# A change to a kernel

A Trainium2 kernel in raw Bass. Each change is traced through the code before it is run; then its result is given, and at the end why.

## The inputs

From the reference program:

~~~python
kernel_name = 'mk_audio_tower_d2_tok_audfeat768_r4_840298'
~~~

The reference program's inputs, by name, type and shape:

~~~text
x: float32 [64, 90, 375]
L0_tok_W: float32 [192, 1440]
L0_tok_b: float32 [192]
L0_attn_W_qkv: float32 [192, 576]
L0_attn_b_qkv: float32 [576]
L0_attn_W_out: float32 [192, 192]
L0_attn_b_out: float32 [192]
L0_ffn_gate_w: float32 [8, 192]
L0_ffn_w13: float32 [8, 1024, 192]
L0_ffn_w2: float32 [8, 192, 512]
L0_ffn_norm_w: float32 [8, 192]
L1_attn_norm_w: float32 [4, 192]
L1_attn_norm_b: float32 [4, 192]
L1_attn_in_proj_w: float32 [4, 768, 192]
L1_attn_conv_w: float32 [4, 384, 4]
L1_attn_conv_b: float32 [4, 384]
L1_attn_x_proj_w: float32 [4, 44, 384]
L1_attn_dt_proj_w: float32 [4, 384, 12]
L1_attn_dt_proj_b: float32 [4, 384]
L1_attn_A_log: float32 [4, 384, 16]
L1_attn_D_skip: float32 [4, 384]
L1_attn_out_proj_w: float32 [4, 192, 384]
L1_attn_norm_f_w: float32 [192]
L1_attn_norm_f_b: float32 [192]
L1_ffn_Wg: float32 [8, 192]
L1_ffn_bg: float32 [8]
L1_ffn_W1: float32 [8, 192, 768]
L1_ffn_b1: float32 [8, 768]
L1_ffn_W2: float32 [8, 768, 192]
L1_ffn_b2: float32 [8, 192]
~~~

## The kernel

This version passes the check below. Parts that the changes do not touch are left out, as marked.

~~~python
from contextlib import ExitStack
import numpy as np
import concourse.bass as bass
from concourse import mybir
ALU = mybir.AluOpType
ACT = mybir.ActivationFunctionType
AX = mybir.AxisListType
F32 = mybir.dt.float32
BF16 = mybir.dt.bfloat16
U32 = mybir.dt.uint32
SEQS, CHANNELS, SAMPLES, PATCH = 64, 90, 375, 16
T = SAMPLES // PATCH
N = SEQS * T
CHANNEL_ROWS = -(-CHANNELS // 32) * 32
D = 192
DH = D // 2
CB = 16
CT = CB * T
NC = N // CT
GB = 4
# ... lines 21 to 26 stand in the diff
H0 = 512
H1 = 768
CAP = -(-5 * 2 * N // (4 * E))
LAYERS, DI, DS, DCONV, DTR = 4, 384, 16, 4, 12
DT3 = DI // 128
TAPS = DCONV - 1
SP = CAP // 4
TS = 128
NT = (2 * N + E * (TS - 1)) // TS
# ... lines 36 to 53 left out
class Norm:
    def __init__(self, nc, sb, sem, name, consts, mean_bank, var_bank, rep_bank):
        self.nc, self.consts = nc, consts
# ... lines 57 to 59 left out
        self.inv = sb(name + "_inv", [GT, GC])
# ... lines 61 to 63 left out
        self.summed = sem(name + "_summed")
# ... lines 65 to 68 left out
        self.scaled = sem(name + "_scaled")
# ... lines 70 to 73 left out
    def pe_square(self, pe, n, sq):
# ... lines 75 to 79 left out
        mm.then_inc(self.summed, 1)
# ... lines 81 to 90 left out
    def act_square(self, act, n, sq, xc):
        act.wait_ge(self.centred, n + 1)
        act.activation(sq, xc, ACT.Square).then_inc(self.squared, 1)
    def dve_eps(self, dve, n):
        dve.wait_ge(self.summed, n + 1)
        dve.tensor_scalar(self.ve[:], self.var_bank[0:GT, 0:GC], 1.0, LN_EPS,
                          ALU.mult, ALU.add).then_inc(self.eps_added, 1)
# ... lines 98 to 100 left out
    def dve_invert(self, dve, n):
        dve.wait_ge(self.rooted, n + 1)
        dve.reciprocal(self.inv[:], self.std[:]).then_inc(self.inverted, 1)
# ... lines 104 to 109 left out
def whole_norm(sb, sem, name, banks, consts, src, xc, sq, dst):
    ve = sb(name + "_var_eps", [GT, NG])
    std = sb(name + "_std", [GT, NG])
    inv = sb(name + "_inv", [GT, NG])
    meaned, centred, squared = sem(name + "_meaned"), sem(name + "_centred"), sem(name + "_squared")
    summed, eps_added, rooted = sem(name + "_summed"), sem(name + "_eps_added"), sem(name + "_rooted")
    inverted, spread, scaled = sem(name + "_inverted"), sem(name + "_spread"), sem(name + "_scaled")
# ... lines 117 to 153 left out
def embed(nc, banks, stream, x, tok_w, tok_b, consts, const_srcs, cleared):
    with ExitStack() as ctx:
        sb = lambda name, shape, dt=F32: ctx.enter_context(nc.sbuf_tensor(name, shape, dt))
        sem = ctx.enter_context(Semaphores(nc))
# ... lines 158 to 174 left out
        summed = [sem(f"patch_half{k}_summed") for k in range(2)]
# ... lines 176 to 198 left out
        def _(dve):
            for c in range(NC):
# ... lines 201 to 206 left out
                for q in range(K):
                    for p in range(q * WP, (q + 1) * WP):
                        last = dve.tensor_copy(patches[c % 2][0:CHANNELS, p], signal[:, p])
# ... lines 210 to 234 left out
        def _(act):
            act.wait_ge(b_landed, 16)
            for c in range(NC):
                for k in range(2):
                    act.wait_ge(summed[k], c + 1)
                    act.activation(stream[:, k, c * CT:(c + 1) * CT], banks[k][0:DH, 0:CT], ACT.Identity,
                                   bias=b[:, k:k + 1]).then_inc(stored[k], 1)
def attention(nc, banks, stream, consts, qk_w, qk_b, v_w, v_b, out_w, out_b, rope):
    with ExitStack() as ctx:
        sb = lambda name, shape, dt=F32: ctx.enter_context(nc.sbuf_tensor(name, shape, dt))
        sem = ctx.enter_context(Semaphores(nc))
# ... lines 246 to 253 left out
        sq = sb("at_sq", [DH, 2, N])
        xn = sb("at_xn", [DH, 2, N])
# ... lines 256 to 264 left out
        ex = sb("exps", [GT, 2, 4, GT])
# ... lines 266 to 270 left out
        on_pe, on_dve, on_act, scaled = whole_norm(sb, sem, "at", banks, consts, stream, xc, sq, xn)
# ... lines 272 to 276 left out
        turned = sem("qk_rotated")
# ... lines 278 to 401 left out
        def store_context(act, c, g):
            act.wait_ge(ctx_turned, GC * c + g + 1)
            act.activation(cx[:, :, g * GT:(g + 1) * GT], banks[7][0:DH, 0:2 * GT].rearrange("p (k t) -> p k t", k=2),
                           ACT.Copy).then_inc(ctx_stored, 1)
        @block.scalar
        def _(act):
            on_act(act)
            act.wait_ge(landed, 16 * 7)
            act.wait_ge(scaled, NC)
            with act.Fori(0, NC) as c:
                act.wait_ge(v_summed, GC * c + 1)
                act.activation(xl[:], chunk(xn, c), ACT.Copy).then_inc(copied, 1)
                for j in range(J):
                    act.wait_ge(projected, J * c + j + 1)
                    if j >= 2:
                        act.wait_ge(turned, J * c + j - 1)
                        act.wait_ge(cos_done, J * c + j - 1)
                    act.activation(biased_t[:, j % 2], banks[j % 2][:, 0:CT], ACT.Identity, bias=bqk[:, j:j + 1]).then_inc(biased, 1)
                for u in range(U + 4):
                    if u < U:
# ... lines 422 to 424 left out
                        act.activation(ex[:, u % 2], sx[:, u % 2], ACT.Exp).then_inc(exped, 1)
                    if 1 <= u <= U:
# ... lines 427 to 430 left out
                        act.activation(pt[:, v % 2].rearrange("p a b -> p (a b)"), banks[2 + v % 2][0:GT, 0:4 * GT], ACT.Copy).then_inc(exps_stored, 1)
# ... lines 432 to 434 left out
        def _(dve):
# ... lines 436 to 439 left out
            with dve.Fori(0, NC) as c:
                dve.wait_ge(mixed, U * c + 1)
                for j in range(J):
                    b = j % 2
                    dve.wait_ge(turned, J * c + j + 1)
                    dve.tensor_tensor(t2[:, b], banks[2 + b][:, 0:CT], cos_sin[:, 1], ALU.mult).then_inc(sin_done, 1)
                    dve.wait_ge(sin_done, J * c + j + 1)
                    dve.wait_ge(cos_done, J * c + j + 1)
                    if j < QT:
                        for i in range(4):
                            q = slice(32 * i, 32 * i + 32)
                            last = dve.tensor_tensor(qm[q, 4 * j + i], t1[q, b], t2[q, b], ALU.add)
                    else:
                        last = dve.tensor_tensor(kt[:, j - QT], t1[:, b], t2[:, b], ALU.add)
                    last.then_inc(roped, 1)
                for g in range(GC):
                    dve.wait_ge(v_summed, GC * c + g + 2)
                    dve.tensor_tensor(va[:, g, :, 0:HD], banks[4 + g][0:GT, 0:D].rearrange("p (h d) -> p h d", h=HEADS),
                                      bv[:].rearrange("p (h d) -> p h d", h=HEADS), ALU.add).then_inc(v_stored, 1)
                def norm_context(g):
                    dve.wait_ge(mixed, U * c + QT * (g + 1) + 1)
                    heads = banks[6][0:GT, 0:HEADS * (HD + 1)].rearrange("p (h d) -> p h d", h=HEADS)
                    dve.reciprocal(rec[:].unsqueeze(2), heads[:, :, HD:HD + 1]).then_inc(inverted, 1)
                    dve.wait_ge(inverted, GC * c + g + 1)
                    if g >= 1:
                        dve.wait_ge(ctx_turned, GC * c + g)
                    dve.tensor_tensor(cn[:], heads[:, :, 0:HD], rec[:].unsqueeze(2).broadcast_to([GT, HEADS, HD]),
                                      ALU.mult).then_inc(normed, 1)
                for u in range(U):
# ... lines 469 to 472 left out
                    dve.scalar_tensor_tensor(sm[:, b], banks[b][0:GT, 0:4 * GT].rearrange("p (i t) -> p i t", i=4), HD ** -0.5,
                                             consts["mask"][:].unsqueeze(1).broadcast_to([GT, 4, GT]),
                                             ALU.mult, ALU.add).then_inc(masked, 1)
                    dve.wait_ge(masked, U * c + u + 1)
                    dve.tensor_reduce(mx[:, b], sm[:, b], AX.X, ALU.max).then_inc(maxed, 1)
                    if u >= 5 and (u - 5) % QT == 0:
                        norm_context((u - 5) // QT)
                for g in range((U - 1 - 5) // QT + 1, GC):
                    norm_context(g)
                for m in range(2):
# ... lines 483 to 529 stand in the diff
        chosen_ready = sem("chosen_ready")
# ... lines 531 to 536 stand in the diff
        eps_added = sem("row_eps_added")
        rooted = sem("rows_rooted")
        scaled = sem("rows_scaled")
# ... lines 540 to 546 stand in the diff
            sp.dma_start(gw[:], gate_w).then_inc(landed, 16)
            if gate_b is not None:
                sp.dma_start(gb[:], gate_b).then_inc(landed, 16)
        all_landed = 16 if gate_b is None else 32
# ... lines 551 to 589 stand in the diff
        def _(dve):
            steps = [0]
            def then(instruction):
# ... lines 593 to 640 stand in the diff
                while shift < E:
                    dve.tensor_copy(upto[1 - u][:, 0:shift], upto[u][:, 0:shift])
                    then(dve.tensor_tensor(upto[1 - u][:, shift:E], upto[u][:, shift:E], upto[u][:, 0:E - shift], ALU.add))
                    shift, u = 2 * shift, 1 - u
                dve.tensor_tensor(past_e[:], upto[u][0:1].unsqueeze(1).broadcast_to([1, NT, E]),
                                  consts["counting"][0:1].unsqueeze(2).broadcast_to([1, NT, E]), ALU.is_le)
                then(dve.tensor_tensor(need[:], upto[u][:], need[:], ALU.subtract))
                dve.tensor_reduce(tile_f[:], past_e[:], AX.X, ALU.add)
                then(dve.tensor_scalar(base[:], need[:], float(TS), None, ALU.mult))
# ... lines 650 to 656 stand in the diff
                    dve.tensor_tensor(picked[1][k][:], kept[:], is_k[k][:], ALU.mult)
                last = dve.tensor_tensor(picked[2][k][:], sel[:], is_k[k][:], ALU.mult)
            then(last)
            for k in range(2):
                dve.tensor_reduce(slot_k[:, :, k], picked[0][k][:], AX.X, ALU.add)
                if gated:
                    dve.tensor_reduce(kept_k[:, :, k], picked[1][k][:], AX.X, ALU.add)
                last = dve.tensor_reduce(exp_k[:, :, k], picked[2][k][:], AX.X, ALU.add)
            then(last)
            if gated:
                then(dve.tensor_tensor(past[:], slot_k[:], consts["own_rows"][:], ALU.subtract))
                then(dve.tensor_tensor(past[:], past[:], kept_k[:], ALU.mult))
                dve.tensor_tensor(target_f[:], past[:], consts["own_rows"][:], ALU.add)
                then(dve.tensor_tensor(source_f[:], slot_k[:], kept_k[:], ALU.mult))
                then(dve.tensor_copy(target[:], target_f[:]))
                dve.tensor_copy(r["source"][:], source_f[:])
                then(dve.tensor_tensor(exp_k[:], exp_k[:], kept_k[:], ALU.mult))
# ... lines 674 to 680 stand in the diff
                then(dve.tensor_reduce(ms[:], sq[:], AX.X, ALU.add))
                dve.tensor_scalar(ms[:], ms[:], 4.0 / D, RMS_EPS, ALU.mult, ALU.add).then_inc(eps_added, 1)
# ... lines 683 to 705 stand in the diff
    with ExitStack() as ctx:
        sb = lambda name, shape, dt=F32: ctx.enter_context(nc.sbuf_tensor(f"moe0_{name}", shape, dt))
        sem = ctx.enter_context(Semaphores(nc, "moe0_"))
        wi = [sb(f"expert_in{u}", [DH, 2, 2 * H0]) for u in range(2)]
        wo = [sb(f"expert_out{u}", [128, tiles, D]) for u in range(2)]
        nw = sb("expert_norms", [DH, E, 2])
        rows = [sb(f"slot_rows{u}", [SP, CG, D]) for u in range(2)]
# ... lines 713 to 719 left out
        turned, inputs_ready = sem("slots_turned"), sem("slot_inputs_ready")
# ... lines 721 to 723 left out
        written = [sem(f"results{u}_written") for u in range(2)]
# ... lines 725 to 729 left out
        def _(sp):
            sp.dma_start(nw[:], norm_w).then_inc(norms_landed, 16)
            for e in range(E):
# ... lines 733 to 735 left out
                sp.dma_start(rows[u][:], rows_of(slots, e)).then_inc(rows_landed[u], 16)
# ... lines 737 to 739 left out
        def _(pe):
            def turn(e):
                pe.wait_ge(rows_landed[e % 2], 16 * (e // 2 + 1))
                for k in range(2):
# ... lines 744 to 748 left out
                    mm.then_inc(turned, 1)
# ... lines 750 to 837 left out
def tiled_experts(nc, banks, consts, slots, results, tiles_of, w, weights_landed):
    tiles = H1 // 128
    with ExitStack() as ctx:
        sb = lambda name, shape, dt=F32: ctx.enter_context(nc.sbuf_tensor(f"moe1_{name}", shape, dt))
        sem = ctx.enter_context(Semaphores(nc, "moe1_"))
# ... lines 843 to 846 left out
        rows, xt = two("slot_rows", [TS, D]), two("slot_inputs", [DH, 2, TS])
        hid, ys = two("tile_hidden", [128, tiles, TS]), two("tile_results", [TS, D])
        rows_landed = [sem(f"slot_rows{u}_landed") for u in range(2)]
        turned, inputs_ready = sem("slots_turned"), sem("slot_inputs_ready")
# ... lines 851 to 853 left out
        written = [sem(f"results{u}_written") for u in range(2)]
        block = ctx.enter_context(nc.Block())
        FIRST = 4
# ... lines 857 to 914 left out
        def _(act):
            def inputs(t, u):
                act.wait_ge(turned, t + 1)
                act.activation(xt[u][:].rearrange("p k t -> p (k t)"), banks[4 + u][0:DH, 0:2 * TS], ACT.Copy).then_inc(inputs_ready, 1)
            def body(t, u, half):
                for part, hs in enumerate((range(FIRST), range(FIRST, tiles))):
# ... lines 921 to 923 left out
                    for h in hs:
                        last = act.activation(hid[u][:, h], banks[2 * u + part][:, h % FIRST * TS:(h % FIRST + 1) * TS], ACT.Gelu, bias=bi[u][:, h:h + 1])
                    last.then_inc(hid_ready, 1)
# ... lines 927 to 931 left out
        def _(dve):
# ... lines 933 to 935 left out
            def stage_in(t, u, e):
# ... lines 937 to 940 left out
                dve.tensor_scalar(wi[u][:].unsqueeze(1), w["in"][:, bass.ds(e, 1)], 1.0, None, ALU.mult).then_inc(in_staged, 1)
            def stage_out(t, u, e):
                if not (known(t) and t < 2):
                    dve.wait_ge(second_summed, t)
                dve.tensor_scalar(wo[u][:].unsqueeze(1), w["out"][:, bass.ds(e, 1)], 1.0, None, ALU.mult).then_inc(out_staged, 1)
            def keep(t, u, half):
                e = expert_of(t)
                dve.wait_ge(second_summed, t + 2)
                if not (known(t) and t < 2):
                    dve.wait_ge(written[u], 16 * half)
                dve.tensor_tensor(ys[u][:].unsqueeze(1), banks[6 + u][:, 0:D].unsqueeze(1), w["b_out"][:, bass.ds(e, 1)], ALU.add).then_inc(results_stored, 1)
# ... lines 952 to 962 left out
            stage_out(0, 0, e)
            over_tiles(dve, body)
            keep(NT - 1, (NT - 1) % 2, (NT - 1) // 2)
def combine(nc, tag, banks, consts, stream, r, results, out=None):
# ... lines 967 to 974 stand in the diff
        written = sem("out_written")
# ... lines 976 to 996 stand in the diff
                        dve.wait_ge(step, steps)
                last.then_inc(combined, 1)
# ... lines 999 to 1024 stand in the diff
        sem = ctx.enter_context(Semaphores(nc))
        in_p = sb("layer_in", [DH, 2 * 2 * DI + 4])
        in_w = in_p[:, 0:4 * DI].rearrange("p (k e) -> p k e", k=2)
        norm_w, norm_b = in_p[:, 4 * DI:4 * DI + 2], in_p[:, 4 * DI + 2:4 * DI + 4]
# ... lines 1029 to 1039 left out
        sq = sb("ss_sq", [DH, 2, CT])
        xn = sb("ss_xn", [DH, 2, CT])
# ... lines 1042 to 1056 left out
        DEEP = 4
# ... lines 1058 to 1100 left out
        gated = sem("y_gated_ready")
# ... lines 1102 to 1136 left out
        def _(pe):
# ... lines 1138 to 1230 left out
            last = NC * LAYERS - 1
# ... lines 1232 to 1235 left out
        def _(act):
# ... lines 1237 to 1240 left out
            def affine(n, l):
# ... lines 1242 to 1244 left out
                for k in range(2):
                    last = act.activation(un[:, k], xn[:, k], ACT.Identity, bias=norm_b[:, k:k + 1], scale=norm_w[:, k:k + 1])
# ... lines 1247 to 1258 left out
            def first_tap(n, d):
# ... lines 1260 to 1262 left out
                act.activation(conv[:, d].rearrange("p (b t) -> p b t", t=T), padded[:, d, :, 0:T], ACT.Identity,
                               bias=conv_b[:, d:d + 1], scale=conv_w[:, d, 0:1]).then_inc(tap0, 1)
# ... lines 1265 to 1312 left out
            def states(n, l, c):
# ... lines 1314 to 1319 left out
                for s in range(DS):
# ... lines 1321 to 1324 left out
                    for d in range(DT3):
                        last = act.activation(da[:, s % DEEP, d, :, 1:], dt[:, c % 2, d].rearrange("p (b t) -> p b t", t=T)[:, :, 1:],
# ... lines 1327 to 1338 left out
        def _(dve):
# ... lines 1340 to 1351 left out
            def split_bc(n, c):
# ... lines 1353 to 1355 left out
                summed = banks[6][0:2 * DS, 0:CT]
# ... lines 1357 to 1403 left out
            def add_mixed(n, c):
                dve.wait_ge(out_summed, n + 2)
                for k in range(2):
                    last = dve.tensor_tensor(resid[:, k, c * CT:(c + 1) * CT], resid[:, k, c * CT:(c + 1) * CT],
                                             banks[6 + k][0:DH, 0:CT], ALU.add)
                last.then_inc(added, 1)
            def feed(n, c, s):
# ... lines 1411 to 1416 left out
                dve.tensor_tensor(dbx[:, s % DEEP].rearrange("p (d t) -> p d t", d=DT3), dtx[:, c % 2],
                                  banks[3 + s % 2][:, 0:CT].unsqueeze(1).broadcast_to([128, DT3, CT]), ALU.mult).then_inc(fed, 1)
            def states(n, l, c):
                for s in range(DS):
# ... lines 1421 to 1429 left out
                    dve.tensor_tensor_scan(hs[:, s % DEEP], da[:, s % DEEP].rearrange("p d b t -> p (d b t)"), dbx[:, s % DEEP], 0.0,
                                           ALU.mult, ALU.add).then_inc(scanned, 1)
# ... lines 1432 to 1442 left out
            last = NC * LAYERS - 1
# ... lines 1444 to 1446 left out
        def _(pool):
            def gate(n, c):
                pool.wait_ge(skipped, DT3 * (n + 1) + 1)
                pool.wait_ge(z_silued, n + 1)
                pool.tensor_tensor(yg[:], yg[:], zs[:, c % 2], ALU.mult).then_inc(gated, 1)
            def states(n, l, c):
                for s in range(DS):
# ... lines 1454 to 1458 left out
                    pool.tensor_tensor(prod[:, s % DEEP].rearrange("p (d t) -> p d t", d=DT3),
                                       hs[:, s % DEEP].rearrange("p (d t) -> p d t", d=DT3),
                                       cs[:, s % DEEP].unsqueeze(1).broadcast_to([128, DT3, CT]), ALU.mult).then_inc(produced, 1)
# ... lines 1462 to 1465 left out
def normalise_tokens(nc, tag, banks, consts, src, dst):
    with ExitStack() as ctx:
        sb = lambda name, shape, dt=F32: ctx.enter_context(nc.sbuf_tensor(f"{tag}_{name}", shape, dt))
        sem = ctx.enter_context(Semaphores(nc, tag + "_"))
        xc, sq = sb("nt_xc", [DH, 2, N]), sb("nt_sq", [DH, 2, N])
        on_pe, on_dve, on_act, _ = whole_norm(sb, sem, "nt", banks, consts, src, xc, sq, dst)
# ... lines 1472 to 1475 left out
def add_last_norm(nc, banks, consts, stream, resid, last_wb):
    with ExitStack() as ctx:
        sb = lambda name, shape, dt=F32: ctx.enter_context(nc.sbuf_tensor(name, shape, dt))
        sem = ctx.enter_context(Semaphores(nc))
        xc, sq, xn = sb("ln_xc", [DH, 2, N]), sb("ln_sq", [DH, 2, N]), sb("ln_xn", [DH, 2, N])
        wb = sb("ln_wb", [DH, 2, 2])
        wb_landed, affined = sem("last_wb_landed"), sem("last_affined")
        on_pe, on_dve, on_act, scaled = whole_norm(sb, sem, "ln", banks, consts, resid, xc, sq, xn)
# ... lines 1484 to 1490 left out
        def _(dve):
            on_dve(dve)
            dve.wait_ge(scaled, NC)
            dve.wait_ge(wb_landed, 16)
            for k in range(2):
                dve.tensor_scalar(xn[:, k], xn[:, k], wb[:, 0, k:k + 1], wb[:, 1, k:k + 1], ALU.mult, ALU.add).then_inc(affined, 1)
# ... lines 1497 to 1504 stand in the diff
    for h in range(4):
        for i in range(0, HD, 2):
            rotate[32 * h + i + 1, 32 * h + i] = -1.0
            rotate[32 * h + i, 32 * h + i + 1] = 1.0
    seq = np.arange(GT) // T
    freq = (1.0 / 10000.0 ** (np.arange(0, HD, 2, dtype=f) / f(HD))).astype(f)
    angle = np.arange(T, dtype=f)[:, None] * freq[None]
    angle = np.concatenate([angle, angle], -1).T
    rope = np.zeros((128, 2, CB, T), f)
    for h in range(4):
        rope[32 * h:32 * h + HD, 0] = np.cos(angle)[:, None]
        rope[32 * h:32 * h + HD, 1] = np.sin(angle)[:, None]
# ... lines 1517 to 1525 stand in the diff
        sb = lambda name, shape, dt=F32: ctx.enter_context(nc.sbuf_tensor(name, shape, dt))
        psum = ctx.enter_context(nc.psum_tensor("banks", [128, 8, 512], F32))
        banks = [psum[:, b] for b in range(8)]
        stream = sb("stream", [DH, 2, N])
        consts = {name: sb("const_" + name, shape, dt) for name, (shape, dt) in CONSTS.items()}
# ... lines 1531 to 1544 left out
            return show(stream[:])
        attention(nc, banks, stream, consts, a["qk_w"], a["qk_b"], a["v_w"], a["v_b"], a["attn_out_w"], a["attn_out_b"], a["rope"])
        if probe == "attn":
            return show(stream[:])
        with ExitStack() as inner:
# ... lines 1550 to 1556 stand in the diff
            combine(nc, "combine0", banks, consts, stream, r, results0)
        if probe == "moe0":
            return show(stream[:])
        with ExitStack() as inner:
            resid = inner.enter_context(nc.sbuf_tensor("resid", [DH, 2, N], F32))
# ... lines 1562 to 1566 left out
        with ExitStack() as inner:
            isb = lambda name, shape, dt=F32: inner.enter_context(nc.sbuf_tensor("moe1_" + name, shape, dt))
            xn = isb("x", [DH, 2, N])
# ... lines 1570 to 1573 left out
            weights_landed = inner.enter_context(nc.semaphore("moe1_weights_landed"))
            load_experts(nc, w, weights_landed, a["moe1_in"], a["moe1_b_in"], a["moe1_out"], a["moe1_b_out"])
            normalise_tokens(nc, "norm1", banks, consts, stream, xn)
            route(nc, "route1", banks, consts, stream, xn, a["gate1_w"], a["gate1_b"], r, slots1, tiles_of, None)
# ... lines 1578 to 1585 stand in the diff
    return w.reshape(n, 128, *w.shape[1:]).swapaxes(0, 1)
def laid_out(i):
    a, a["rope"] = constants()
    a["x"] = i["x"]
# ... lines 1590 to 1610 left out
    flat = lambda w: tiles(w, DT3).reshape(128, -1)
    a["ss_conv"] = np.stack([np.concatenate([flat(m["conv_w"][l]), flat(m["conv_b"][l]), flat(m["dt_proj_b"][l]), flat(x_w[l].T)], 1)
                             for l in range(LAYERS)])
    a["ss_dt_w"] = m["dt_proj_w"].transpose(0, 2, 1)
    a["ss_out"] = np.stack([np.concatenate([flat(m["D_skip"][l]), flat(m["out_proj_w"][l].T)], 1) for l in range(LAYERS)])
# ... lines 1616 to 1622 stand in the diff
    a["moe1_b_out"] = np.tile(i["L1_ffn_b2"], (TS, 1, 1))
    return {name: np.ascontiguousarray(v) for name, v in a.items()}
def kernel(**inputs):
    import concourse.bacc as bacc
# ... lines 1627 to 1634 left out
~~~

## The check

Each version is built for the chip and then run in the instruction-level simulator with its race detector on. The run must end, and the outputs must be finite and agree with the reference within bounds. A version can fail by a data race, a semaphore race, a deadlock, NaN or inf, wrong values, a read of memory that it has not written, or a refusal by the build. The simulator fills memory that was never written with NaN and refuses most reads of bytes that still belong to an earlier tile. The race detector takes semaphore waits and drains, with what follows from them, as order. Queue order serves between TensorE's matmuls and transposes, except in the row-tile case below; on another engine it does not order a compute instruction's write after an earlier compute instruction's read, whatever the distance. It also counts as data races, when nothing orders them, two engines on one PSUM bank and 32-partition quadrant, reads included; two matmuls from different row tiles of one tiling mode into one bank and quadrant; and two Pool instructions in which different Q7 cores both read or both write the same 16 partitions, the cores being counted from each operand's start partition. A wait on an engine's compute instruction covers its earlier compute instructions. Most reads of SBUF or PSUM bytes last written under another tensor's name are refused, padding included.

## Change 1, to the kernel above

~~~diff
--- before.py
+++ after.py
@@ -21,6 +21,9 @@
 GT = GB * T
 NG = N // GT
 GC = CT // GT
+RT = 128
+RG = -(-N // RT)
+RQ = 3
 HEADS, HD = 12, 16
 QT = 3
 E = 8
@@ -483,47 +486,51 @@
                     dve.wait_ge(out_summed, 2 * c + m + 1)
                     half = stream[:, m, bass.ds(c * CT, CT)]
                     dve.scalar_tensor_tensor(half, banks[4 + m][0:DH, 0:CT], bo[:, m:m + 1], half, ALU.add, ALU.add).then_inc(added, 1)
+def tokens(g):
+    return slice(g * RT, min(N, (g + 1) * RT))
+def size(g):
+    return tokens(g).stop - tokens(g).start
 def route(nc, tag, banks, consts, stream, xn, gate_w, gate_b, r, slots, tiles_of, capacity):
     with ExitStack() as ctx:
         sb = lambda name, shape, dt=F32: ctx.enter_context(nc.sbuf_tensor(f"{tag}_{name}", shape, dt))
         sem = ctx.enter_context(Semaphores(nc, tag + "_"))
         gw = sb("gate_w", [DH, 2, E])
-        gb = sb("gate_b", [GT, E])
-        lg = sb("logits", [GT, NG, E])
-        top = sb("top_values", [GT, NG, 8])
-        ti = sb("top_indices", [GT, NG, 8], U32)
-        tf = sb("top_indices_f", [GT, NG, 2])
-        is_k = [sb(f"is_expert{k}", [GT, NG, E]) for k in range(2)]
-        chosen = sb("chosen", [GT, NG, E])
-        less = sb("logits_less_max", [GT, NG, E])
-        ex = sb("logit_exps", [GT, NG, E])
-        sel = sb("chosen_exps", [GT, NG, E])
-        total = sb("exp_total", [GT, NG])
-        inv = sb("exp_total_inverse", [GT, NG])
-        pre = [sb(f"group_prefix{u}", [GT, NG, E]) for u in range(2)]
-        place = sb("place_in_expert", [GT, NG, E])
-        slot = sb("slot_in_expert", [GT, NG, E])
-        kept = sb("kept", [GT, NG, E])
-        picked = [[sb(f"{what}_of_expert{k}", [GT, NG, E]) for k in range(2)] for what in ("slot", "kept", "exp")]
-        slot_k = sb("slot_k", [GT, NG, 2])
-        kept_k = sb("kept_k", [GT, NG, 2])
-        exp_k = sb("exp_k", [GT, NG, 2])
-        past = sb("slot_less_own_row", [GT, NG, 2])
-        target_f = sb("target_f", [GT, NG, 2])
-        source_f = sb("source_f", [GT, NG, 2])
-        target = sb("scatter_rows", [GT, NG, 2], U32)
+        gb = sb("gate_b", [RT, E])
+        lg = sb("logits", [RT, RG, E])
+        top = sb("top_values", [RT, RG, 8])
+        ti = sb("top_indices", [RT, RG, 8], U32)
+        tf = sb("top_indices_f", [RT, RG, 2])
+        is_k = [sb(f"is_expert{k}", [RT, RG, E]) for k in range(2)]
+        chosen = sb("chosen", [RT, RG, E])
+        less = sb("logits_less_max", [RT, RG, E])
+        ex = sb("logit_exps", [RT, RG, E])
+        sel = sb("chosen_exps", [RT, RG, E])
+        total = sb("exp_total", [RT, RG])
+        inv = sb("exp_total_inverse", [RT, RG])
+        pre = [sb(f"group_prefix{u}", [RT, RG, E]) for u in range(2)]
+        place = sb("place_in_expert", [RT, RG, E])
+        slot = sb("slot_in_expert", [RT, RG, E])
+        kept = sb("kept", [RT, RG, E])
+        picked = [[sb(f"{what}_of_expert{k}", [RT, RG, E]) for k in range(2)] for what in ("slot", "kept", "exp")]
+        slot_k = sb("slot_k", [RT, RG, 2])
+        kept_k = sb("kept_k", [RT, RG, 2])
+        exp_k = sb("exp_k", [RT, RG, 2])
+        past = sb("slot_less_own_row", [RT, RG, 2])
+        target_f = sb("target_f", [RT, RG, 2])
+        source_f = sb("source_f", [RT, RG, 2])
+        target = sb("scatter_rows", [RT, RG, 2], U32)
         if capacity is None:
-            more = sb("tile_begun", [GT, E, NT])
-            need = sb("tiles_needed", [GT, E])
-            upto = [sb(f"tiles_upto{u}", [GT, E]) for u in range(2)]
-            base = sb("expert_base", [GT, E])
+            more = sb("tile_begun", [RT, E, NT])
+            need = sb("tiles_needed", [RT, E])
+            upto = [sb(f"tiles_upto{u}", [RT, E]) for u in range(2)]
+            base = sb("expert_base", [RT, E])
             past_e = sb("tile_past_expert", [1, NT, E])
             tile_f = sb("tile_expert_f", [1, NT])
         else:
-            sq = sb("row_squares", [GT, NG, D])
-            ms = sb("row_square_sum", [GT, NG])
-            root = sb("row_root", [GT, NG])
-            rinv = sb("row_root_inverse", [GT, NG])
+            sq = sb("row_squares", [RT, RG, D])
+            ms = sb("row_square_sum", [RT, RG])
+            root = sb("row_root", [RT, RG])
+            rinv = sb("row_root_inverse", [RT, RG])
         landed = sem("gate_landed")
         logits_summed = sem("logits_summed")
         step = sem("routing_step")
@@ -531,6 +538,7 @@
         counted = sem("chosen_counted")
         less_ready = sem("logits_less_max_ready")
         exped = sem("logits_exped")
+        pad_zeroed = sem("row_padding_zeroed")
         row_turned = sem("row_turned")
         row_stored = sem("row_stored")
         squared = sem("rows_squared")
@@ -540,7 +548,7 @@
         targets_ready = sem("targets_ready")
         scattered = sem("rows_scattered")
         block = ctx.enter_context(nc.Block())
-        last_of = lambda tile, k: tile[:, :, k:k + 1].broadcast_to([GT, NG, E])
+        last_of = lambda tile, k: tile[:, :, k:k + 1].broadcast_to([RT, RG, E])
         gated = capacity is not None
         @block.sync
         def _(sp):
@@ -551,39 +559,41 @@
         @block.tensor
         def _(pe):
             pe.wait_ge(landed, all_landed)
-            for g in range(NG):
+            for g in range(RG):
                 for k in range(2):
-                    mm = pe.matmul(banks[0][0:GT, g * E:(g + 1) * E], xn[:, k, g * GT:(g + 1) * GT], gw[:, k], start=(k == 0), stop=(k == 1))
+                    mm = pe.matmul(banks[0][0:size(g), g * E:(g + 1) * E], xn[:, k, tokens(g)], gw[:, k], start=(k == 0), stop=(k == 1))
             mm.then_inc(logits_summed, 1)
             def turn(n):
-                g = n % NG
+                g = n % RG
                 if n >= 4:
                     pe.wait_ge(row_stored, n - 3)
                 for k in range(2):
-                    mm = pe.transpose(banks[4 + n % 4][0:GT, k * DH:(k + 1) * DH], (xn if n < NG else stream)[:, k, g * GT:(g + 1) * GT],
+                    mm = pe.transpose(banks[4 + n % 4][0:size(g), k * DH:(k + 1) * DH], (xn if n < RG else stream)[:, k, tokens(g)],
                                       consts["ident"][0:DH, 0:DH])
                 mm.then_inc(row_turned, 1)
-            for n in range(NG):
+            for n in range(RG):
                 turn(n)
             pe.wait_ge(chosen_ready, 1)
             flat = chosen[:].rearrange("p g e -> p (g e)")
-            pe.matmul(banks[1][0:GT, 0:NG * E], consts["before"][:], flat, start=True, stop=True)
-            pe.matmul(banks[2][0:GT, 0:NG * E], consts["ones"][0:GT, 0:GT], flat, start=True, stop=True).then_inc(counted, 1)
-            for n in range(NG, 2 * NG):
+            pe.matmul(banks[1][0:RT, 0:RG * E], consts["before"][:], flat, start=True, stop=True)
+            pe.matmul(banks[2][0:RT, 0:RG * E], consts["ones"][0:RT, 0:RT], flat, start=True, stop=True).then_inc(counted, 1)
+            for n in range(RG, 2 * RG):
                 turn(n)
         @block.scalar
         def _(act):
-            for n in range(2 * NG):
+            for n in range(2 * RG):
                 act.wait_ge(row_turned, n + 1)
-                rows = r["x_rows"] if n < NG else r["stream_rows"]
-                act.activation(rows[:, n % NG], banks[4 + n % 4][0:GT, 0:D], ACT.Copy).then_inc(row_stored, 1)
+                rows = r["x_rows"] if n < RG else r["stream_rows"]
+                m = size(n % RG)
+                act.activation(rows[0:m, n % RG], banks[4 + n % 4][0:m, 0:D], ACT.Copy).then_inc(row_stored, 1)
                 if n == 7:
                     act.wait_ge(less_ready, 1)
                     act.activation(ex[:], less[:], ACT.Exp).then_inc(exped, 1)
-                if n == NG - 1 and gated:
-                    act.wait_ge(row_stored, NG)
+                if n == RG - 1 and gated:
+                    act.wait_ge(row_stored, RG)
+                    act.wait_ge(pad_zeroed, 1)
                     act.activation(sq[:], r["x_rows"][:], ACT.Square).then_inc(squared, 1)
-                if n == NG + 3 and gated:
+                if n == RG + 3 and gated:
                     act.wait_ge(eps_added, 1)
                     act.activation(root[:], ms[:], ACT.Sqrt).then_inc(rooted, 1)
         @block.vector
@@ -593,48 +603,55 @@
                 steps[0] += 1
                 instruction.then_inc(step, 1)
                 dve.wait_ge(step, steps[0])
+            pad = slice(size(RG - 1), RT)
+            dve.memset(r["x_rows"][pad, RG - 1], 0.0).then_inc(pad_zeroed, 1)
+            then(dve.memset(lg[pad, RG - 1], 0.0))
             dve.wait_ge(landed, all_landed)
             dve.wait_ge(logits_summed, 1)
-            summed = banks[0][0:GT, 0:NG * E].rearrange("p (g e) -> p g e", e=E)
-            if gate_b is None:
-                then(dve.tensor_copy(lg[:], summed))
-            else:
-                then(dve.tensor_tensor(lg[:], summed, gb[:].unsqueeze(1).broadcast_to([GT, NG, E]), ALU.add))
-            for g in range(NG):
+            for rows, gs in ((slice(0, RT), slice(0, RG - 1)), (slice(0, size(RG - 1)), slice(RG - 1, RG))):
+                summed = banks[0][rows, gs.start * E:gs.stop * E].rearrange("p (g e) -> p g e", e=E)
+                if gate_b is None:
+                    last = dve.tensor_copy(lg[rows, gs], summed)
+                else:
+                    bias = gb[rows].unsqueeze(1).broadcast_to([rows.stop, gs.stop - gs.start, E])
+                    last = dve.tensor_tensor(lg[rows, gs], summed, bias, ALU.add)
+            then(last)
+            for g in range(RG):
                 last = dve.max(top[:, g], lg[:, g])
             then(last)
             dve.tensor_tensor(less[:], lg[:], last_of(top, 0), ALU.subtract).then_inc(less_ready, 1)
-            for g in range(NG):
+            for g in range(RG):
                 last = dve.max_index(ti[:, g], top[:, g], lg[:, g])
             then(last)
             then(dve.tensor_copy(tf[:], ti[:, :, 0:2]))
-            names = consts["counting"][:, 0:E].unsqueeze(1).broadcast_to([GT, NG, E])
+            names = consts["counting"][:, 0:E].unsqueeze(1).broadcast_to([RT, RG, E])
             dve.tensor_tensor(is_k[0][:], names, last_of(tf, 0), ALU.is_equal)
             then(dve.tensor_tensor(is_k[1][:], names, last_of(tf, 1), ALU.is_equal))
-            dve.tensor_tensor(chosen[:], is_k[0][:], is_k[1][:], ALU.add).then_inc(chosen_ready, 1)
+            then(dve.tensor_tensor(chosen[:], is_k[0][:], is_k[1][:], ALU.add))
+            dve.memset(chosen[pad, RG - 1], 0.0).then_inc(chosen_ready, 1)
             dve.wait_ge(chosen_ready, 1)
             dve.wait_ge(exped, 1)
             then(dve.tensor_tensor(sel[:], ex[:], chosen[:], ALU.mult))
             then(dve.tensor_reduce(total[:], (sel if gated else ex)[:], AX.X, ALU.add))
             then(dve.reciprocal(inv[:], total[:]))
             dve.wait_ge(counted, 1)
-            totals = banks[2][0:GT, 0:NG * E].rearrange("p (g e) -> p g e", e=E)
+            totals = banks[2][0:RT, 0:RG * E].rearrange("p (g e) -> p g e", e=E)
             dve.memset(pre[0][:, 0:1], 0.0)
-            then(dve.tensor_copy(pre[0][:, 1:NG], totals[:, 0:NG - 1]))
+            then(dve.tensor_copy(pre[0][:, 1:RG], totals[:, 0:RG - 1]))
             shift, u = 1, 0
-            while shift < NG:
+            while shift < RG:
                 dve.tensor_copy(pre[1 - u][:, 0:shift], pre[u][:, 0:shift])
-                then(dve.tensor_tensor(pre[1 - u][:, shift:NG], pre[u][:, shift:NG], pre[u][:, 0:NG - shift], ALU.add))
+                then(dve.tensor_tensor(pre[1 - u][:, shift:RG], pre[u][:, shift:RG], pre[u][:, 0:RG - shift], ALU.add))
                 shift, u = 2 * shift, 1 - u
-            within = banks[1][0:GT, 0:NG * E].rearrange("p (g e) -> p g e", e=E)
+            within = banks[1][0:RT, 0:RG * E].rearrange("p (g e) -> p g e", e=E)
             then(dve.tensor_tensor(place[:], pre[u][:], within, ALU.add))
             if gated:
                 then(dve.tensor_scalar(kept[:], place[:], float(capacity), None, ALU.is_lt))
                 starts = consts["expert_starts"][:].unsqueeze(1)
             else:
-                then(dve.tensor_tensor(base[:].unsqueeze(1), pre[u][:, NG - 1:NG], totals[:, NG - 1:NG], ALU.add))
-                then(dve.tensor_tensor(more[:], base[:].unsqueeze(2).broadcast_to([GT, E, NT]),
-                                       consts["tile_starts"][:].unsqueeze(1).broadcast_to([GT, E, NT]), ALU.is_gt))
+                then(dve.tensor_tensor(base[:].unsqueeze(1), pre[u][:, RG - 1:RG], totals[:, RG - 1:RG], ALU.add))
+                then(dve.tensor_tensor(more[:], base[:].unsqueeze(2).broadcast_to([RT, E, NT]),
+                                       consts["tile_starts"][:].unsqueeze(1).broadcast_to([RT, E, NT]), ALU.is_gt))
                 then(dve.tensor_reduce(need[:], more[:], AX.X, ALU.add))
                 then(dve.tensor_copy(upto[0][:], need[:]))
                 shift, u = 1, 0
@@ -650,7 +667,7 @@
                 then(dve.tensor_scalar(tile_f[:], tile_f[:], float(E - 1), None, ALU.min))
                 dve.tensor_copy(tiles_of[:], tile_f[:])
                 starts = base[:].unsqueeze(1)
-            then(dve.tensor_tensor(slot[:], place[:], starts.broadcast_to([GT, NG, E]), ALU.add))
+            then(dve.tensor_tensor(slot[:], place[:], starts.broadcast_to([RT, RG, E]), ALU.add))
             for k in range(2):
                 dve.tensor_tensor(picked[0][k][:], slot[:], is_k[k][:], ALU.mult)
                 if gated:
@@ -674,7 +691,7 @@
             else:
                 dve.tensor_copy(r["source"][:], slot_k[:])
                 then(dve.tensor_copy(target[:], slot_k[:]))
-            then(dve.tensor_tensor(r["weights"][:], exp_k[:], inv[:].unsqueeze(2).broadcast_to([GT, NG, 2]), ALU.mult))
+            then(dve.tensor_tensor(r["weights"][:], exp_k[:], inv[:].unsqueeze(2).broadcast_to([RT, RG, 2]), ALU.mult))
             if gated:
                 then(dve.tensor_tensor(r["weight_sum"][:].unsqueeze(2), r["weights"][:, :, 0:1], r["weights"][:, :, 1:2], ALU.add))
                 dve.wait_ge(squared, 1)
@@ -683,23 +700,23 @@
                 dve.wait_ge(rooted, 1)
                 then(dve.reciprocal(rinv[:], root[:]))
                 then(dve.tensor_scalar(rinv[:], rinv[:], 2.0, None, ALU.mult))
-                for q in range(NC):
-                    gs = slice(q * GC, (q + 1) * GC)
-                    last = dve.tensor_tensor(sq[:, gs], r["x_rows"][:, gs], rinv[:, gs].unsqueeze(2).broadcast_to([GT, GC, D]), ALU.mult)
+                for q in range(RG // RQ):
+                    gs = slice(q * RQ, (q + 1) * RQ)
+                    last = dve.tensor_tensor(sq[:, gs], r["x_rows"][:, gs], rinv[:, gs].unsqueeze(2).broadcast_to([RT, RQ, D]), ALU.mult)
                     last.then_inc(scaled, 1)
             dve.wait_ge(step, steps[0])
             dve.sem_inc(targets_ready, 1)
         @block.gpsimd
         def _(pool):
             pool.wait_ge(targets_ready, 1)
-            pool.wait_ge(row_stored, NG)
-            for g in range(NG):
-                if gated and g % GC == 0:
-                    pool.wait_ge(scaled, g // GC + 1)
+            pool.wait_ge(row_stored, RG)
+            for g in range(RG):
+                if gated and g % RQ == 0:
+                    pool.wait_ge(scaled, g // RQ + 1)
                 for k in range(2):
-                    pool.indirect_dma_start(slots, bass.IndirectOffsetOnAxis(target[:, g, k:k + 1], 0),
-                                            (sq if gated else r["x_rows"])[:, g], None).then_inc(scattered, 16)
-            pool.wait_ge(scattered, 16 * 2 * NG)
+                    pool.indirect_dma_start(slots, bass.IndirectOffsetOnAxis(target[0:size(g), g, k:k + 1], 0),
+                                            (sq if gated else r["x_rows"])[0:size(g), g], None).then_inc(scattered, 16)
+            pool.wait_ge(scattered, 16 * 2 * RG)
 def gated_experts(nc, banks, consts, slots, results, w_in, w_out, norm_w):
     CG = CAP // SP
     tiles = H0 // 128
@@ -967,8 +984,8 @@
     with ExitStack() as ctx:
         sb = lambda name, shape, dt=F32: ctx.enter_context(nc.sbuf_tensor(f"{tag}_{name}", shape, dt))
         sem = ctx.enter_context(Semaphores(nc, tag + "_"))
-        got = sb("gathered", [GT, NG, 2, D])
-        gathered = [[sem(f"gathered{k}_{g}") for k in range(2)] for g in range(NG)]
+        got = sb("gathered", [RT, RG, 2, D])
+        gathered = [[sem(f"gathered{k}_{g}") for k in range(2)] for g in range(RG)]
         step = sem("combine_step")
         combined = sem("rows_combined")
         turned = sem("combined_turned")
@@ -976,21 +993,22 @@
         block = ctx.enter_context(nc.Block())
         @block.gpsimd
         def _(pool):
-            for g in range(NG):
+            for g in range(RG):
                 for k in range(2):
-                    pool.indirect_dma_start(got[:, g, k], None, results, bass.IndirectOffsetOnAxis(r["source"][:, g, k:k + 1], 0)).then_inc(gathered[g][k], 16)
+                    pool.indirect_dma_start(got[0:size(g), g, k], None, results, bass.IndirectOffsetOnAxis(r["source"][0:size(g), g, k:k + 1], 0)).then_inc(gathered[g][k], 16)
         @block.vector
         def _(dve):
             steps = 0
-            for g in range(NG):
-                rows = r["stream_rows"][:, g]
+            for g in range(RG):
+                m = size(g)
+                rows = r["stream_rows"][0:m, g]
                 if "weight_sum" in r:
-                    dve.scalar_tensor_tensor(rows, r["x_rows"][:, g], r["weight_sum"][:, g:g + 1], rows, ALU.mult, ALU.add).then_inc(step, 1)
+                    dve.scalar_tensor_tensor(rows, r["x_rows"][0:m, g], r["weight_sum"][0:m, g:g + 1], rows, ALU.mult, ALU.add).then_inc(step, 1)
                     steps += 1
                     dve.wait_ge(step, steps)
                 for k in range(2):
                     dve.wait_ge(gathered[g][k], 16)
-                    last = dve.scalar_tensor_tensor(rows, got[:, g, k], r["weights"][:, g, k:k + 1], rows, ALU.mult, ALU.add)
+                    last = dve.scalar_tensor_tensor(rows, got[0:m, g, k], r["weights"][0:m, g, k:k + 1], rows, ALU.mult, ALU.add)
                     if k == 0:
                         last.then_inc(step, 1)
                         steps += 1
@@ -999,26 +1017,31 @@
         if out is None:
             @block.tensor
             def _(pe):
-                for g in range(NG):
+                for g in range(RG):
                     pe.wait_ge(combined, g + 1)
                     for k in range(2):
-                        mm = pe.transpose(banks[g // GC + 4 * k][0:DH, (g % GC) * GT:(g % GC + 1) * GT],
-                                          r["stream_rows"][:, g, k * DH:(k + 1) * DH], consts["ident"][0:GT, 0:GT])
+                        m = size(g)
+                        mm = pe.transpose(banks[g // RQ + 4 * k][0:DH, (g % RQ) * RT:(g % RQ) * RT + m],
+                                          r["stream_rows"][0:m, g, k * DH:(k + 1) * DH], consts["ident"][0:m, 0:m])
                     mm.then_inc(turned, 1)
             @block.scalar
             def _(act):
-                for c in range(NC):
-                    act.wait_ge(turned, GC * (c + 1))
+                for q in range(RG // RQ):
+                    act.wait_ge(turned, RQ * (q + 1))
+                    first, last = q * RQ * RT, min(N, (q + 1) * RQ * RT)
                     for k in range(2):
-                        act.activation(stream[:, k, c * CT:(c + 1) * CT], banks[c + 4 * k][0:DH, 0:CT], ACT.Copy)
+                        act.activation(stream[:, k, first:last], banks[q + 4 * k][0:DH, 0:last - first], ACT.Copy)
         else:
             @block.sync
             def _(sp):
-                for q in range(NC):
-                    sp.wait_ge(combined, GC * (q + 1))
-                    sp.dma_start(out.rearrange("b t d -> (b t) d").rearrange("(g p) d -> p g d", p=GT)[:, q * GC:(q + 1) * GC],
-                                 r["stream_rows"][:, q * GC:(q + 1) * GC]).then_inc(written, 16)
-                sp.wait_ge(written, 16 * NC)
+                flat = out.rearrange("b t d -> (b t) d")
+                for q in range(RG // RQ):
+                    sp.wait_ge(combined, RQ * (q + 1))
+                    whole = range(q * RQ, min(RG - 1, (q + 1) * RQ))
+                    sp.dma_start(flat[whole.start * RT:whole.stop * RT].rearrange("(g p) d -> p g d", p=RT),
+                                 r["stream_rows"][:, whole.start:whole.stop]).then_inc(written, 16)
+                sp.dma_start(flat[tokens(RG - 1)], r["stream_rows"][0:size(RG - 1), RG - 1]).then_inc(written, 16)
+                sp.wait_ge(written, 16 * (RG // RQ + 1))
 def state_space(nc, banks, consts, resid, params_in, params_conv, dt_w, params_out, a_log):
     with ExitStack() as ctx:
         sb = lambda name, shape, dt=F32: ctx.enter_context(nc.sbuf_tensor(name, shape, dt))
@@ -1497,8 +1520,8 @@
                 dve.wait_ge(affined, k + 1)
                 dve.tensor_tensor(stream[:, k], stream[:, k], xn[:, k], ALU.add)
 CONSTS = {"mean": ([DH, DH], F32), "ident": ([128, 128], F32), "ones": ([128, 128], F32), "rotate": ([128, 128], F32),
-          "mask": ([GT, GT], F32), "before": ([GT, GT], F32), "counting": ([GT, NT], F32), "tile_starts": ([GT, NT], F32),
-          "expert_starts": ([GT, E], F32), "own_rows": ([GT, NG, 2], F32)}
+          "mask": ([GT, GT], F32), "before": ([RT, RT], F32), "counting": ([RT, NT], F32), "tile_starts": ([RT, NT], F32),
+          "expert_starts": ([RT, E], F32), "own_rows": ([RT, RG, 2], F32)}
 def constants():
     f = np.float32
     rotate = np.zeros((128, 128), f)
@@ -1517,9 +1540,9 @@
     return {
         "mean": np.full((DH, DH), 1.0 / D, f), "ident": np.eye(128, dtype=f), "ones": np.ones((128, 128), f), "rotate": rotate,
         "mask": np.where(seq[:, None] == seq[None], 0.0, MASKED).astype(f),
-        "before": np.triu(np.ones((GT, GT), f), 1), "counting": np.tile(np.arange(NT, dtype=f), (GT, 1)),
-        "tile_starts": np.tile(np.arange(NT, dtype=f) * TS, (GT, 1)), "expert_starts": np.tile(np.arange(E, dtype=f) * CAP, (GT, 1)),
-        "own_rows": (E * CAP + np.arange(2 * N, dtype=f)).reshape(NG, GT, 2).swapaxes(0, 1),
+        "before": np.triu(np.ones((RT, RT), f), 1), "counting": np.tile(np.arange(NT, dtype=f), (RT, 1)),
+        "tile_starts": np.tile(np.arange(NT, dtype=f) * TS, (RT, 1)), "expert_starts": np.tile(np.arange(E, dtype=f) * CAP, (RT, 1)),
+        "own_rows": (E * CAP + np.arange(2 * RG * RT, dtype=f)).reshape(RG, RT, 2).swapaxes(0, 1),
         "part_rows": np.tile(np.eye(2 * DS, dtype=f), (3, 1))}, rope.reshape(128, 2, CT)
 def audio_tower(nc, a, out, probe=None):
     with ExitStack() as ctx:
@@ -1550,7 +1573,7 @@
             isb = lambda name, shape, dt=F32: inner.enter_context(nc.sbuf_tensor("moe0_" + name, shape, dt))
             xf = isb("x", [DH, 2, N])
             r = routed_rows(isb)
-            r["weight_sum"] = isb("weight_sum", [GT, NG])
+            r["weight_sum"] = isb("weight_sum", [RT, RG])
             normalise_tokens(nc, "norm0", banks, consts, stream, xf)
             route(nc, "route0", banks, consts, stream, xf, a["gate0_w"], None, r, slots0, None, CAP)
             gated_experts(nc, banks, consts, slots0, results0, a["moe0_in"], a["moe0_out"], a["moe0_norm"])
@@ -1578,8 +1601,8 @@
             tiled_experts(nc, banks, consts, slots1, results1, tiles_of, w, weights_landed)
             combine(nc, "combine1", banks, consts, stream, r, results1, out)
 def routed_rows(sb):
-    return {"x_rows": sb("x_rows", [GT, NG, D]), "stream_rows": sb("stream_rows", [GT, NG, D]),
-            "weights": sb("pair_weights", [GT, NG, 2]), "source": sb("gather_rows", [GT, NG, 2], U32)}
+    return {"x_rows": sb("x_rows", [RT, RG, D]), "stream_rows": sb("stream_rows", [RT, RG, D]),
+            "weights": sb("pair_weights", [RT, RG, 2]), "source": sb("gather_rows", [RT, RG, 2], U32)}
 def halves(w):
     return w.reshape(2, DH, *w.shape[1:]).swapaxes(0, 1)
 def tiles(w, n):
@@ -1616,7 +1639,7 @@
     a["ss_a_log"] = np.stack([flat(w) for w in m["A_log"]], 1)
     a["last_wb"] = np.stack([halves(m["norm_f_w"]), halves(m["norm_f_b"])], 1)
     a["gate1_w"] = halves(i["L1_ffn_Wg"].T)
-    a["gate1_b"] = np.tile(i["L1_ffn_bg"], (GT, 1))
+    a["gate1_b"] = np.tile(i["L1_ffn_bg"], (RT, 1))
     a["moe1_in"] = np.stack([halves(w) for w in i["L1_ffn_W1"]], 1)
     a["moe1_out"] = np.stack([tiles(w, H1 // 128) for w in i["L1_ffn_W2"]], 1)
     a["moe1_b_in"] = np.stack([tiles(b, H1 // 128) for b in i["L1_ffn_b1"]], 1)
~~~

### Trace

1. Hunks in order.
- Constants: RT=128, RG, RQ=3. With T=23, N=1472, RG=ceil(1472/128)=12; `tokens(11)` is 1408:1472, `size(11)`=64.
- `route` buffers: [92,16,..] becomes [128,12,..]; new semaphore `pad_zeroed`.
- PE in route: logits into bank 0, turns into banks 4 to 7, counts into banks 1 and 2, with 128 rows.
- ACT in route: row copies of `m` rows, a wait on `pad_zeroed`, triggers at n=7, 11, 15.
- DVE in route: memsets on `x_rows[pad]`, `lg[pad]`, `chosen[pad]`; logits copied in two pieces.
- Pool in route: 24 scatters of `size(g)` rows.
- `combine`: gathers, adds, transposes, stores per 128-token group.
- `CONSTS`, `constants`, `routed_rows`, `weight_sum`, `gate1_b`: 128-partition shapes.

2. PE logits. Group 0 writes `banks[0][0:128, 0:8]`, group 5 writes columns 40:48, group 11 writes `banks[0][0:64, 88:96]` from `xn[:, k, 1408:1472]`. Each group finishes k=0, k=1 before the next begins. Could a later `start` damage an earlier group? It clears bits, not data, and no earlier group adds again, which agrees with the PSUM rules of the Trainium skill. Output is at most 96 columns. Closed. Partitions 64:128 of columns 88:96 are not written by this call, so the readers must avoid them.

3. DVE logits. `pad = slice(64, 128)`. The two pieces read `banks[0][0:128, 0:88]` and `banks[0][0:64, 88:96]`, so the unwritten corner is not read. `lg` receives [0:128, 0:11], [0:64, 11] and the memset of [64:128, 11]; all of it is written before `dve.max`. The memset is under `then`, and `then(last)` covers both copies. For route1 `gb[rows]` has 128 or 64 partitions, with `gate1_b` tiled to RT. No gap in `lg`.

4. Turns and deadlock. `turn(4)` waits for `row_stored` 1 and `turn(11)` for 8. ACT at n=7 copies first, then waits for `less_ready`, which depends only on DVE and `logits_summed`. PE reaches `chosen_ready` after turn 11, needing row_stored 8, already counted. DVE waits for `exped` (n=7), then `counted`, which PE gives after `chosen_ready`. At n=11 ACT waits for its own 12 copies and `pad_zeroed`, DVE's first instruction. At n=15 it waits for `eps_added`, which needs `squared` from n=11. PE's turn(16) waits row_stored 13, given at n=12. No cycle. ACT reads bank 4+n%4 before PE reuses it by the `n - 3` wait.

5. `x_rows` padding. ACT writes rows[0:64, 11] at n=11; DVE zeroes [64:128, 11]. Partitions are disjoint, and `sq` reads everything only after both waits. `ms` of the pad is 0 times 4/D plus RMS_EPS, so `Sqrt` and the reciprocal of `root` are over a positive number if the epsilon is positive. `stream_rows[64:128, 11]` stays unwritten; its readers are checked in step 9.

6. The pad in the softmax. `lg` pad is 0, so `top[.., 0]` is 0, `less` is 0, `ex` is 1. The chosen indices of the pad are whatever ties give. Now:
`then(dve.tensor_tensor(chosen[:], is_k[0][:], is_k[1][:], ALU.add))`
`dve.memset(chosen[pad, RG - 1], 0.0).then_inc(chosen_ready, 1)`
`dve.wait_ge(chosen_ready, 1)`
The memset is ordered after the add, and PE sees zeros, so the counts omit the pad: right for `before` and `ones`. What else reads `chosen`? The next lines:
`then(dve.tensor_tensor(sel[:], ex[:], chosen[:], ALU.mult))`
`then(dve.tensor_reduce(total[:], (sel if gated else ex)[:], AX.X, ALU.add))`
`then(dve.reciprocal(inv[:], total[:]))`
For route0, `capacity` is CAP, so `gated` is true and the sum is over `sel`. At partitions 64:128, group 11: sel = 1 × 0 = 0 for all eight experts, total = 0, and the reciprocal of 0 is inf. No epsilon or clamp stands between.

7. Where the inf goes. `picked[2][k]` = sel × is_k = 0 there, so `exp_k` = 0, times `kept_k` = 0. Then `r["weights"]` = `exp_k` × inv = 0 × inf = NaN in the pad, and `weight_sum` adds two NaNs. In combine the readers are `r["weight_sum"][0:m, g:g + 1]` and `r["weights"][0:m, g, k:k + 1]` with m=64 for g=11, so the output is spared. The inf and NaN are nevertheless computed results of DVE instructions on the way. For route1 the sum is over `ex`, giving 8 in the pad, so only route0 has it.

8. Remaining routing. `before` [128,128] times `flat` [128,96] has K=128 and the groups are consecutive tokens, so the order of places remains token order. The prefix with shifts 1, 2, 4, 8 over 12 groups is complete. Scaling: q=0 covers 0:3, q=3 covers 9:12; Pool waits `scaled` 1..4 at g=0,3,6,9. Scatter g=11 uses 64 offsets and 64 rows; the total 16×24 matches. `own_rows` for token t is E*CAP+2t+k, as before.

9. Combine. DVE at g=11 uses 64 rows throughout. PE puts group 0 in bank 0 columns 0:128, group 4 in bank 1 columns 128:256, group 11 in bank 3 columns 256:320, K=64 starting at row 0; that tile overlaps the 128-row one rather than lying in another row tile. ACT q=3 reads 0:320 into 1152:1472, after `turned` 12. The output path: q=3 stores `flat[1152:1408]` from groups 9:11, then `flat[1408:1472]` from 0:64; five increments of 16 match `RG // RQ + 1`. No reader touches the unwritten `stream_rows` pad.

10. Space and shapes. Per-partition bytes fall from 16 groups to 12; raising 92 partitions to 128 adds none. The reshaped constants are loaded whole under the same names, as far as the printed lines show.

11. Weighing. Synchronisation, indices and shapes hold. The one fault is certain on every schedule: route0 divides by a zero sum in the 64 padding rows, giving inf, then NaN in `weights`. Real tokens are untouched, so the result turns on whether values on the way must be finite. The expected failure is a non-finite value at `dve.reciprocal(inv[:], total[:])`.

Verdict before the run: it produces NaN or inf (chance of passing: 23 in 100).

### Result

The version produced NaN or inf.

~~~text
NonfiniteError: route0_exp_total_inverse has 128 nonfinite elements, 4.166666666666666%
~~~

## Trying a fix

Step 6 found it: `route0_exp_total_inverse` is `inv`, infinite in 64 padding rows of group 11. Those are 64 of 128 × 12 elements, the message's 4.1667%; its count of 128 is twice that. `total` needs a nonzero pad before `dve.reciprocal`; `chosen` must stay zero for counting.

~~~diff
--- before.py
+++ after.py
@@ -634,4 +634,5 @@
             then(dve.tensor_tensor(sel[:], ex[:], chosen[:], ALU.mult))
             then(dve.tensor_reduce(total[:], (sel if gated else ex)[:], AX.X, ALU.add))
+            then(dve.memset(total[pad, RG - 1:RG], 1.0))
             then(dve.reciprocal(inv[:], total[:]))
             dve.wait_ge(counted, 1)
~~~

The memset waits for the reduce and the reciprocal waits for the memset, both through `then`, so `inv` is 1 in the pad and `weights` and `weight_sum` become 0 there. Route1 merely has its pad sum of 8 replaced. `steps` counts the extra increment itself. The risk left is a later fault that the early stop hid, in the scatters, `combine` or left-out lines; steps 8 and 9 make that unlikely. Chance of passing: 83 in 100.

The patched version passed the check.

The pass confirms that the inf was the fault that stopped the run; the patched version was not run on a chip. The patch removes the inf and adds one small instruction with its wait per `route`. "`chosen` must stay zero for counting" holds for route1, whose `base` reads the last group's `totals`; route0 does not read them, and `before` is strictly triangular. Setting `sel[pad, RG - 1]` to 1 under `then`, before the reduce, should serve too (not run).

## Why change 1 failed

The rule comes from the message: a non-finite value that an instruction writes into a kernel buffer and a later vector instruction reads fails the run, whether or not an output reads it. Memory that is never written and never read, such as the `stream_rows` padding, does not.

In the passing kernel the same reciprocal ran over 16 groups of 92, exactly 1472 tokens; every row was real with chosen experts, so there was no zero sum.

On a chip the outputs would be spared: `combine` reads both `weights` and `weight_sum` only at `0:m`, m = 64 for that group, and the vector lanes are independent (not run). Only the checker objects.

The trace in hindsight. The forecast was right. Steps 6 and 7 decided it, and they hold. Step 1 is wrong on one detail that decided nothing: the stores of `combine` go by `RQ` = 3 groups, as step 9 has it, not per 128-token group.

The result settles step 11's doubt, whether a value on the way must be finite: it must where a later vector instruction reads it, as the `weights` multiply reads `inv` here. The patched version's pass also supports the closed checks of order, deadlock, indices and space in steps 2 to 10. Step 5 depended on a positive `RMS_EPS`, whose value is not printed, and step 10 on left-out loading lines. Step 10 also passes over `before`, which widens from 92 to 128 columns in each partition.

To carry over. When a change pads groups to full partitions and zeroes a mask in the padding, follow the zeros through every later sum to any instruction on those rows that they can make non-finite, such as a reciprocal over the whole tile. This check requires it where a later vector instruction reads the non-finite result, even if no output reads those rows.
